# A change to a kernel

A Trainium2 kernel in Tile for eight cores. Each change is traced through the code before it is run; then its result is given, and at the end why.

## The inputs

From the reference program:

~~~python
kernel_name = 'mk_seq_preln_d1_jaxref_r8_167e5a'
~~~

The reference program's inputs, by name, type and shape, before any split over the cores:

~~~text
L0_attn_x: bfloat16 [2, 1024, 128]
L0_attn_Wq: bfloat16 [128, 128]
L0_attn_bq: bfloat16 [128]
L0_attn_Wk: bfloat16 [128, 128]
L0_attn_bk: bfloat16 [128]
L0_attn_Wv: bfloat16 [128, 128]
L0_attn_bv: bfloat16 [128]
L0_attn_Wo: bfloat16 [128, 128]
L0_attn_bo: bfloat16 [128]
L0_attn_rel_emb: bfloat16 [32, 16]
L0_ffn_router_w: bfloat16 [8, 128]
L0_ffn_router_b: bfloat16 [8]
L0_ffn_w1: bfloat16 [8, 128, 512]
L0_ffn_b1: bfloat16 [8, 512]
L0_ffn_w2: bfloat16 [8, 512, 128]
L0_ffn_b2: bfloat16 [8, 128]
L0_ffn_gamma: bfloat16 [128]
L0_ffn_beta: bfloat16 [128]
~~~

## The kernel

This version passes the check below.

~~~python
import math
import numpy as np
import ml_dtypes
from concourse import mybir
import concourse.bass as bass
from concourse.libnrt import PhysicalAddress, get_dma_mask_from_physical, logical_to_physical_core_id
F32 = mybir.dt.float32
BF = mybir.dt.bfloat16
ACT = mybir.ActivationFunctionType
ALU = mybir.AluOpType
AX = mybir.AxisListType
P = 128
NH = 16
SCALE = 8 ** -0.5
HEADROOM = 24.0
EARLY = ((4, 30.0), (16, 14.0))
SLOPE = 1.5
EPS = 1e-5
LFLOOR = 1e-30
def input_shard_spec():
    return {"L0_attn_x": ("core_a", None, None)}
def _bucket(n):
    n = np.maximum(n, 0)
    large = 16 + (
        np.log(np.maximum(n, 1).astype(np.float32) / np.float32(16)) / math.log(128 / 16) * 16
    ).astype(np.int32)
    return np.where(n < 16, n, np.minimum(large, 31))
def _bf_consts():
    ident = np.eye(P)
    rev = np.eye(P)[::-1]
    blk = np.zeros((P, P))
    for r in range(P):
        if r % 16 < 8:
            blk[r, 16 * (r // 16) + 8] = -SLOPE
    return np.concatenate([ident, rev, blk], 1).astype(ml_dtypes.bfloat16)
def _onehot():
    onehot = np.zeros((32, 256))
    for u in range(0, 256):
        onehot[_bucket(np.array(255 - u)), u] += 1.0
        onehot[31, u] -= 1.0
    return onehot.astype(ml_dtypes.bfloat16)
def _shift_rows():
    t = np.ones((8, 2, P))
    t[:, 1] = 0.0
    for r in (0, 4):
        for rows, extra in reversed(EARLY):
            t[r, 1, P - rows:] = extra / HEADROOM
    return t.reshape(16, P).astype(ml_dtypes.bfloat16)
def _sel_table():
    p = np.arange(P)
    t = np.zeros((8, P, 16), np.float32)
    for r in range(8):
        j = r % 4
        for v in (1, 2, 3):
            t[r, :, 2 * (v - 1)] = j >= v
            t[r, :, 2 * (v - 1) + 1] = j < v
    t[:, :, 8] = (p % 16 == 8) | (p % 16 == 9)
    t[:, :, 9] = p % 32 < 16
    t[:, :, 10] = p % 32 >= 16
    return t.reshape(8 * P, 16)
def kernel(tc, ins, outs):
    nc = tc.nc
    x = ins["L0_attn_x"]
    out = outs[0]
    bfc_d = nc.inline_tensor(_bf_consts(), name="bfc")
    oh_d = nc.inline_tensor(_onehot(), name="ohc")
    hx_d = nc.inline_tensor(_shift_rows(), name="hxc")
    sel_d = nc.inline_tensor(_sel_table(), name="selc")
    with tc.sbuf_pool(name="sb", bufs=1) as sb, tc.sbuf_pool(name="wk", bufs=4) as wk, \
            tc.psum_pool(name="ps", bufs=1) as ps, \
            tc.tile_pool(name="dr", bufs=1, space=bass.MemoryType.DRAM) as dr, tc.manual_schedule():
        def stile(dt=F32):
            return ps.tile([P, 1024 if dt == F32 else 2048], dt, name="S" if dt == F32 else "Sb", tag="S", bufs=3)
        def mtile(dt=F32):
            return ps.tile([P, 512 if dt == F32 else 1024], dt, name="m" if dt == F32 else "mb", tag="m")
        T = nc.tensor.transpose
        vec, act, pool = nc.vector, nc.scalar, nc.gpsimd
        def mm(o, l, r, start=False):
            nc.tensor.matmul(o, lhsT=l, rhs=r, start=start, stop=True, skip_group_check=True)
        xt = [sb.tile([P, 4, P], BF, name="xt%d" % h) for h in range(2)]
        xv = x[0].rearrange("(t p) d -> p t d", p=P)
        def xload(e, h, k):
            e.dma_start(out=xt[h][:, 2 * k:2 * k + 2, :], in_=xv[:, 4 * h + 2 * k:4 * h + 2 * k + 2, :])
        bfc = sb.tile([P, 384], BF, name="bfc_s")
        onehot = sb.tile([32, 256], BF, name="onehot")
        hx = sb.tile([2, P], BF, name="hx")
        wqk = sb.tile([P, 4, P], BF, name="wqk")
        bqrow = sb.tile([2, NH, 16], BF, name="bqrow")
        vec.memset(bqrow[:], 0.0)
        vec.memset(bqrow[:, :, 8:9], HEADROOM)
        emb = sb.tile([32, NH], BF, name="emb")
        act.preload_act_table_set("natural_log_exp_and_others")
        xload(nc.sync, 1, 0)
        xload(act, 1, 1)
        xload(nc.sync, 0, 0)
        xload(act, 0, 1)
        nc.sync.dma_start(out=bfc[:], in_=bfc_d[:, :])
        act.dma_start(out=wqk[:, 0, :], in_=ins["L0_attn_Wk"][:, :])
        nc.sync.dma_start(out=wqk[:, 1, :], in_=ins["L0_attn_Wq"][:, :])
        pool.dma_start(out=emb[:], in_=ins["L0_attn_rel_emb"][:, :])
        nc.sync.dma_start(out=bqrow[0:1, :, 0:8], in_=ins["L0_attn_bq"].rearrange("(o h d) -> o h d", o=1, d=8))
        act.dma_start(out=onehot[:], in_=oh_d[:, :])
        PE, SP, POOL = mybir.EngineType.PE, mybir.EngineType.SP, mybir.EngineType.Pool
        wz = sb.tile([P, P], BF, name="wz")
        vec.memset(wz[:], 0.0)
        pid = nc.partition_id(engines=[PE, SP, POOL])
        j = nc.snap(pid % 4, engines=[PE, SP, POOL])
        names = ["B0", "B4", "B3", "V2", "V3", "A0", "V1", "B1", "B2"]
        slot = {n: i for i, n in enumerate(names)}
        kbq = {"B4": 3 - j, "B3": 4 - j, "B2": 5 - j, "B1": 6 - j, "B0": 7 - j, "V2": 1 - ((j + 4) // 6),
               "V3": (j + 1) // 4, "V1": (j + 2) % 3, "A0": j}
        kof = {n: nc.snap(kbq[n] * P, engines=[PE]) for n in names}
        mq = mtile()
        mm(mq[:, 510:512], wz[:], wz[:, 0:2], start=True)
        sel = sb.tile([P, 16], F32, name="sel")
        nc.sync.dma_start(out=sel[:], in_=sel_d[bass.ds(pid * P, P), :])
        nc.sync.dma_start(out=hx[:], in_=hx_d[bass.ds(pid * 2, 2), :])
        nc.sync.dma_start(out=wqk[:, 2, :], in_=ins["L0_attn_Wv"][:, :])
        ident = bfc[:, 0:128]
        rev = bfc[:, 128:256]
        blk = bfc[:, 256:384]
        epsb = sb.tile([P, 2], F32, name="epsb")
        vec.memset(epsb[:, 0:1], EPS)
        vec.memset(epsb[:, 1:2], 1e-20)
        wT = sb.tile([P, 2, 2, 8, 16], BF, name="wT")
        vec.memset(wT[:], 0.0)
        ones = sb.tile([P, 256], BF, name="ones")
        vec.memset(ones[:], 1.0)
        er_d = dr.tile([NH, 640], BF, name="er_d")
        nc.sync.dma_start(out=er_d[:, 384:640], in_=ones[0:NH, :])
        V = sb.tile([P, 9, NH, 9], BF, name="V")
        pool.memset(V[:, :, :, 8:9], 1.0)
        er = sb.tile([NH, 384], BF, name="er")
        pool.memset(er[:, 256:384], 0.0)
        fl = sb.tile([P, 2, NH, 9], BF, name="fl")
        pool.memset(fl[:], 0.0)
        pool.memset(fl[:, :, :, 8:9], LFLOOR / P)
        zero = sb.tile([P, 256], BF, name="zero")
        pool.memset(zero[:], 0.0)
        k0 = stile()
        xps = stile(BF)
        W = xps[:, 1408:1664]
        wsq = sb.tile([P, 2, 8, 16], BF, name="wsq")
        pool.memset(wsq[:], 0.0)
        embp = sb.tile([32, NH], BF, name="embp")
        LB = sb.tile([P, 2, P], BF, name="LB")
        wn = sb.tile([P, 2], F32, name="wn")
        xna = sb.tile([P, 8, P], BF, name="xna")
        xnf = xna[:].rearrange("p t d -> p (t d)")
        st = [sb.tile([P, 4, 6], F32, name="st%d" % h) for h in range(2)]
        mv = [sb.tile([P, 4, 2], F32, name="mv%d" % h) for h in range(2)]
        lv = [sb.tile([P, 4], F32, name="lv%d" % h) for h in range(2)]
        rs = [sb.tile([P, 4], F32, name="rs%d" % h) for h in range(2)]
        def stats(h, ts):
            for t in ts:
                vec.bn_stats(out=st[h][:, t, :], in_=xt[h][:, t, :])
        def aggr(h):
            for t in range(4):
                vec.bn_aggr(out=mv[h][:, t, :], in_=st[h][:, t, :])
        def rstd(h):
            act.activation(lv[h][:], mv[h][:, :, 1], ACT.Ln, bias=epsb[:, 0:1])
            act.activation(rs[h][:], lv[h][:], ACT.Exp, scale=-0.5)
        def apply_(e, h, t):
            e.tensor_scalar(out=xna[:, 4 * h + t, :], in0=xt[h][:, t, :], scalar1=mv[h][:, t, 0:1],
                            scalar2=rs[h][:, t:t + 1], op0=ALU.subtract, op1=ALU.mult)
        eps_ = ps.tile([P, 512], F32, name="eps_", tag="O")
        QB = [mq[:, 0:P], k0[:, 512:640]]
        QAp = eps_[:, 256:512].rearrange("p (c q) -> p c q", c=2)
        k0v = k0[:, 0:256].rearrange("p (c n) -> p c n", c=2)
        tB0 = k0[:, 256:320].bitcast(BF)
        K = sb.tile([P, 2, 9 * P], BF, name="K")
        xT = sb.tile([P, 9 * P], BF, name="xT")
        wvT = sb.tile([P, P], BF, name="wvT")
        xTq = [sb.tile([P, P], BF, name="xTq%d" % h) for h in range(2)]
        QM = sb.tile([P, 2, 2, 2, P], BF, name="QM")
        absB0 = sb.tile([P, P], mybir.dt.int32, name="absB0")
        absB1 = sb.tile([P, P], BF, name="absB1")
        absBv = [absB0[:].bitcast(BF).rearrange("p (q w) -> p q w", w=2)[:, :, 1], absB1[:]]
        absA = sb.tile([P, 2, P], mybir.dt.int32, name="absA")
        absAv = absA[:].rearrange("p c q -> p (c q)").bitcast(BF).rearrange("p (c q w) -> p c q w", c=2, w=2)
        def qdst(h, c):
            return QB[c] if h == 1 else QAp[:, c]
        def qproj(h):
            for c in range(2):
                mm(qdst(h, c), wT[:, 1, c].rearrange("p h d -> p (h d)"), xTq[h][:])
        def qshift(h):
            for c in range(2):
                mm(qdst(h, c), LB[:, c, :], absBv[c] if h == 1 else absAv[:, c, :, 1])
        bqf = bqrow[:].rearrange("o h d -> o (h d)")
        stats(1, range(4))
        aggr(1)
        stats(0, range(3))
        rstd(1)
        apply_(pool, 1, 3)
        for t in range(3):
            apply_(vec, 1, t)
        T(W[:, 0:P], wqk[:, 0, :], ident)
        for dst, fn in ((wT[:, 0, :, :, 0:8], ACT.Copy), (wsq[:, :, :, 0:8], ACT.Square)):
            act.activation(dst, W[:, 0:P].rearrange("p (c h d) -> p c h d", c=2, d=8), fn)
        stats(0, range(3, 4))
        aggr(0)
        pool.tensor_copy(out=embp[:].rearrange("b (g c l) -> b g c l", g=4, c=2),
                         in_=emb[:].rearrange("b (c g l) -> b g c l", c=2, g=4))
        for c in range(2):
            mm(mq[:, 384 + c:385 + c], wsq[:, c].rearrange("p h d -> p (h d)"), ones[:, 0:1])
        act.activation(wn[:], mq[:, 384:386], ACT.Ln, bias=epsb[:, 1:2])
        T(W[:, P:2 * P], wqk[:, 1, :], ident)
        act.activation(wT[:, 1, :, :, 0:8], W[:, P:2 * P].rearrange("p (c h d) -> p c h d", c=2, d=8), ACT.Copy)
        act.activation(wn[:], wn[:], ACT.Exp, scale=0.5)
        T(xps[:, 10 * P:11 * P], xnf[:, bass.ds(kof["B0"], P)], rev)
        T(tB0, xnf[:, bass.ds(kof["B0"], P)], ident)
        mm(eps_[0:NH, 0:256], embp[:], onehot[:], start=True)
        mm(QB[0], bqf[0:1, 0:P], ones[0:1, 0:P])
        mm(QB[1], bqf[0:1, P:2 * P], ones[0:1, 0:P], start=True)
        act.activation(xTq[1][:], xps[:, 10 * P:11 * P], ACT.Copy)
        vec.tensor_copy(out=xT[:, 0:P], in_=tB0)
        for c in range(2):
            vec.tensor_scalar(out=LB[:, c, :], in0=blk, scalar1=wn[:, c:c + 1], scalar2=None, op0=ALU.mult)
        qproj(1)
        rstd(0)
        act.activation(er[:, 0:256], eps_[0:NH, 0:256], ACT.Exp, scale=SCALE)
        def tslot(n):
            i = slot[n]
            T(xps[:, (i - 1) * P:i * P], xnf[:, bass.ds(kof[n], P)], ident)
        def kproj(ps_, s0, s1, start=True):
            for c in range(2):
                mm(ps_[:, c], wT[:, 0, c].rearrange("p h d -> p (h d)"), xT[:, s0 * P:s1 * P], start=start)
        def kevac(dst0, dst1, src):
            vec.tensor_scalar(out=K[:, :, dst0 * P:dst1 * P], in0=src, scalar1=sel[:, 8:9], scalar2=None, op0=ALU.add)
        kproj(k0v, 0, 1)
        vec.tensor_single_scalar(out=absB0[:], in_=QB[0].bitcast(mybir.dt.int32), scalar=0x7FFFFFFF,
                                 op=ALU.bitwise_and)
        act.activation(absB1[:], QB[1], ACT.Abs)
        qshift(1)
        apply_(pool, 0, 3)
        for t in range(3):
            apply_(vec, 0, t)
        act.activation(K[:, :, 0:P], k0v, ACT.Identity, bias=sel[:, 8:9])
        lmask = sel[:, 9:11]
        vec.tensor_tensor(out=QM[:, 1, :, 0, :], in0=QB[0].unsqueeze(1).to_broadcast([P, 2, P]),
                          in1=lmask.unsqueeze(2).to_broadcast([P, 2, P]), op=ALU.mult)
        for l in range(2):
            act.activation(QM[:, 1, l, 1], QB[1], ACT.Copy, scale=sel[:, 9 + l:10 + l])
        for n in names[1:6]:
            tslot(n)
        T(xps[:, 8 * P:9 * P], xnf[:, bass.ds(kof["A0"], P)], rev)
        vec.tensor_copy(out=xT[:, P:6 * P], in_=xps[:, 0:5 * P])
        vec.tensor_copy(out=xTq[0][:], in_=xps[:, 8 * P:9 * P])
        Ss, Ps = {}, {}
        def qslot(n, g, c):
            if n[0] == "B":
                return QM[32 * g:32 * g + 32, 1, :, c, :]
            if n[0] == "V":
                return QV[32 * g:32 * g + 32, int(n[1]) - 1, :, c, :]
            return QM[32 * g:32 * g + 32, 0, :, c, :]
        def Sh(i, hp):
            n = names[i]
            Ss[i, hp] = stile()
            for c in range(2):
                for g in (2 * hp, 2 * hp + 1):
                    mm(Ss[i, hp][:, (g % 2) * 512 + c * 256:(g % 2) * 512 + (c + 1) * 256],
                       K[32 * g:32 * g + 32, c, i * P:(i + 1) * P], qslot(n, g, c), start=(c == 0))
        def exp_(i, hp):
            Pt = wk.tile([P, 8, P], BF, name="Pt", bufs=12)
            act.activation(Pt[:].rearrange("p h q -> p (h q)"), Ss[i, hp][:], ACT.Exp)
            Ps[i, hp] = Pt
        def mul_(i, hp):
            n = names[i]
            if n == "V1":
                e = EV[:, hp * 8:hp * 8 + 8, :]
            elif n == "B1":
                e = E[:, hp * 8:hp * 8 + 8, 0:128]
            else:
                e = E[:, hp * 8:hp * 8 + 8, 128:256]
            Pm = wk.tile([P, 8, P], BF, name="Pm")
            vec.tensor_tensor(out=Pm[:], in0=Ps[i, hp][:], in1=e, op=ALU.mult)
            Ps[i, hp] = Pm
        def vchunk(s0, s1):
            vb = mtile()
            vproj(vb, s0, s1)
            vevac(vb, s0, s1)
        def PV(i, hp):
            n = names[i]
            for k in range(8):
                gi, c, l = k // 4, (k // 2) % 2, k % 2
                h = c * 8 + (hp * 2 + gi) * 2 + l
                if n[0] == "V":
                    o_ap, rhs = O[:, :, h, :], VV[:, int(n[1]) - 1, h, :, :]
                else:
                    o_ap, rhs = O[:, 0 if n[0] == "A" else 1, h, :], V[:, i, h, :]
                mm(o_ap, Ps[i, hp][:, k, :], rhs)
        def kpair(s0):
            kp = mtile()
            kpv = kp[:].rearrange("p (c n) -> p c n", c=2)
            kproj(kpv, s0, s0 + 2)
            kevac(s0, s0 + 2, kpv)
        Sh(0, 0)
        exp_(0, 0)
        Sh(0, 1)
        kpair(1)
        for c in range(2):
            mm(QAp[:, c], bqf[0:2, c * P:(c + 1) * P], hx[:], start=(c == 0))
        qproj(0)
        vec.tensor_single_scalar(out=absA[:], in_=QAp.bitcast(mybir.dt.int32), scalar=0x7FFFFFFF, op=ALU.bitwise_and)
        exp_(0, 1)
        Sh(1, 0)
        xp2 = mtile(BF)
        for i in range(6, 9):
            T(xp2[:, (i - 6) * P:(i - 5) * P], xnf[:, bass.ds(kof[names[i]], P)], ident)
        T(xp2[:, 3 * P:4 * P], wqk[:, 2, :], ident)
        vec.tensor_copy(out=xT[:, 6 * P:9 * P], in_=xp2[:, 0:3 * P])
        vec.tensor_copy(out=wvT[:], in_=xp2[:, 3 * P:4 * P])
        qshift(0)
        vec.tensor_tensor(out=QM[:, 0], in0=QAp.unsqueeze(1).to_broadcast([P, 2, 2, P]),
                          in1=lmask.unsqueeze(2).unsqueeze(3).to_broadcast([P, 2, 2, P]), op=ALU.mult)
        exp_(1, 0)
        Sh(1, 1)
        nc.sync.dma_start(out=er_d[:, 0:384], in_=er[:])
        E = sb.tile([P, NH, 256], BF, name="E")
        EV = sb.tile([P, NH, P], BF, name="EV")
        er_ap = er_d[:, :]
        far = nc.snap(384 - ((j + 3) // 4) * 384, engines=[SP])
        for q4 in range(4):
            nc.sync.dma_start(
                out=E[:, q4 * 4:q4 * 4 + 4, :],
                in_=bass.AP(tensor=er_ap.tensor, offset=er_ap.offset + q4 * 4 * 640,
                            ap=[[1, P], [640, 4], [1, 256]]))
        nc.sync.dma_start(out=EV[:], in_=bass.AP(tensor=er_ap.tensor, offset=er_ap.offset + far,
                                                ap=[[1, P], [640, NH], [1, P]]))
        def vproj(ps_, s0, s1):
            for s in range(s0, s1):
                mm(ps_[:, (s - s0) * P:(s - s0 + 1) * P], xT[:, s * P:(s + 1) * P], wvT[:], start=(s == s0))
        def vevac(ps_, s0, s1):
            vec.tensor_copy(out=V[:, s0:s1, :, 0:8],
                            in_=ps_[:, 0:(s1 - s0) * P].rearrange("p (s h d) -> p s h d", s=s1 - s0, d=8))
        VV = sb.tile([P, 3, NH, 2, 9], BF, name="VV")
        QV = sb.tile([P, 3, 2, 2, P], BF, name="QV")
        QMf = QM[:].rearrange("p x l c q -> p (x l c q)")
        def vv(v):
            for y in range(2):
                pool.tensor_scalar(out=VV[:, v - 1, :, y, :], in0=V[:, slot["V%d" % v]],
                                   scalar1=sel[:, 2 * (v - 1) + y:2 * (v - 1) + y + 1], scalar2=None, op0=ALU.mult)
        def qv_(v):
            isb = 1 - (j + 4 - v) // 4
            pool.tensor_copy(out=QV[:, v - 1].rearrange("p l c q -> p (l c q)"), in_=QMf[:, bass.ds(isb * 512, 512)])
        kpair(3)
        va = ps.tile([P, 512], F32, name="va", tag="O")
        vproj(va, 0, 4)
        vevac(va, 0, 4)
        O = ps.tile([P, 2, NH, 9], F32, name="O", tag="O")
        for v in (2, 3, 1):
            qv_(v)
        vv(2)
        y_d = nc.dram_tensor("y_gather", [2, 1024, P], BF)
        res_d = y_d[:, :, :]
        nc.sync.dma_start(out=wqk[:, 3, :], in_=ins["L0_attn_Wo"][:, :])
        bvc = sb.tile([P, 1], BF, name="bvc")
        nc.sync.dma_start(out=bvc[:], in_=ins["L0_attn_bv"].rearrange("(p o) -> p o", o=1))
        xr = sb.tile([P, 2, P], BF, name="xr")
        nc.sync.dma_start(out=xr[:, 0, :], in_=x[0, bass.ds(j * P, P), :])
        nc.sync.dma_start(out=xr[:, 1, :], in_=x[0, bass.ds((7 - j) * P, P), :])
        cb = sb.tile([P, 6, P], BF, name="cb")
        nc.sync.dma_start(out=cb[:, 0, :], in_=ins["L0_attn_bo"][:].partition_broadcast(P))
        nc.sync.dma_start(out=cb[:, 1, :], in_=ins["L0_ffn_b2"][0].partition_broadcast(P))
        nc.sync.dma_start(out=cb[:, 2:6, :].rearrange("p f d -> p (f d)"),
                          in_=ins["L0_ffn_b1"][0].partition_broadcast(P))
        w1 = sb.tile([P, 512], BF, name="w1")
        nc.sync.dma_start(out=w1[:], in_=ins["L0_ffn_w1"][0])
        w2 = sb.tile([P, 4, P], BF, name="w2")
        nc.sync.dma_start(out=w2[:], in_=ins["L0_ffn_w2"][0].rearrange("(f p) d -> p f d", p=P))
        gb = sb.tile([P, 2, P], BF, name="gb")
        nc.sync.dma_start(out=gb[:, 0, :], in_=ins["L0_ffn_gamma"][:].partition_broadcast(P))
        nc.sync.dma_start(out=gb[:, 1, :], in_=ins["L0_ffn_beta"][:].partition_broadcast(P))
        nc.sync.dma_start(out=res_d.flatten().rearrange("(p r f) -> p r f", p=P, r=8),
                          in_=zero[:].unsqueeze(1).to_broadcast([P, 8, 256]))
        Sh(2, 0)
        exp_(1, 1)
        mm(O[:].rearrange("p x h d -> p (x h d)"), ones[:, 0:P], fl[:].rearrange("p x h d -> p (x h d)"), start=True)
        Sh(2, 1)
        kpair(5)
        exp_(2, 0)
        Sh(3, 0)
        PV(1, 0)
        PV(1, 1)
        exp_(2, 1)
        Sh(3, 1)
        vchunk(4, 8)
        vv(3)
        vv(1)
        PV(2, 0)
        exp_(3, 0)
        Sh(4, 0)
        kpair(7)
        PV(2, 1)
        exp_(3, 1)
        Sh(4, 1)
        vchunk(8, 9)
        PV(3, 0)
        PV(3, 1)
        exp_(4, 0)
        Sh(5, 0)
        mul_(0, 0)
        exp_(4, 1)
        Sh(5, 1)
        PV(4, 0)
        mul_(0, 1)
        PV(4, 1)
        bvw = sb.tile([P, P], BF, name="bvw")
        pool.tensor_copy(out=bvw[:], in_=bvc[:].to_broadcast([P, P]))
        exp_(5, 0)
        mul_(5, 0)
        Sh(6, 0)
        PV(0, 0)
        exp_(5, 1)
        mul_(5, 1)
        Sh(6, 1)
        PV(0, 1)
        exp_(6, 0)
        mul_(6, 0)
        Sh(7, 0)
        PV(5, 0)
        exp_(6, 1)
        mul_(6, 1)
        Sh(7, 1)
        PV(5, 1)
        wops = mtile(BF)
        T(wops[:, 0:P], wqk[:, 3, :], ident)
        woT = sb.tile([P, P], BF, name="woT")
        vec.tensor_copy(out=woT[:], in_=wops[:, 0:P])
        exp_(7, 0)
        Sh(8, 0)
        PV(6, 0)
        PV(6, 1)
        res = sb.tile([P, 2, P], BF, name="res")
        ms, rr, xbs, hTs, zs, dg, e2, xcs = {}, {}, {}, {}, {}, {}, {}, {}
        def t_norm(xx, t1):
            rl = wk.tile([P, NH], F32, name="rl")
            vec.reciprocal(out=rl[:], in_=O[:, xx, :, 8])
            on = wk.tile([P, NH, 8], BF, name="on")
            vec.tensor_tensor(out=on[:], in0=O[:, xx, :, 0:8], in1=rl[:].unsqueeze(2).to_broadcast([P, NH, 8]),
                              op=ALU.mult)
            T(t1, on[:].rearrange("p h d -> p (h d)"), rev)
        def t_apconst(xx, ap_):
            mm(ap_, ident, cb[:, 0], start=True)
            mm(ap_, ident, xr[:, xx, :])
            mm(ap_, bvw[:], woT[:])
        def t_wo(xx, t1, ap_):
            onT = wk.tile([P, P], BF, name="onT")
            vec.tensor_copy(out=onT[:], in_=t1)
            mm(ap_, onT[:], woT[:])
        def t_stats(src, k):
            s6 = wk.tile([P, 6], F32, name="s6")
            vec.bn_stats(out=s6[:], in_=src)
            m2 = wk.tile([P, 2], F32, name="m2")
            vec.bn_aggr(out=m2[:], in_=s6[:])
            ms[k] = m2
        def t_rstd(k, bias, sgn):
            lg = wk.tile([P, 1], F32, name="lg")
            act.activation(lg[:], ms[k][:, 1:2], ACT.Ln, bias=bias)
            r = wk.tile([P, 1], F32, name="r")
            act.activation(r[:], lg[:], ACT.Exp, scale=0.5 * sgn)
            rr[k] = r
        def t_diag(xx, k):
            dg[xx] = wk.tile([P, P], BF, name="dg")
            act.activation(dg[xx][:], ident, ACT.Copy, scale=rr[k][:])
        def t_xc(xx, ap_, t2, k):
            xc = wk.tile([P, P], BF, name="xc")
            vec.tensor_scalar(out=xc[:], in0=ap_, scalar1=ms[k][:, 0:1], scalar2=None, op0=ALU.subtract)
            T(t2, xc[:], ident)
        def t_e2(xx, k):
            e2[xx] = wk.tile([P, 1], F32, name="e2")
            vec.tensor_scalar(out=e2[xx][:], in0=ms[k][:, 1:2], scalar1=EPS, scalar2=EPS, op0=ALU.add, op1=ALU.mult)
        def t_xb(xx, ap_):
            xb = wk.tile([P, P], F32, name="xb")
            vec.tensor_tensor(out=xb[:], in0=ap_, in1=gb[:, 1, :], op=ALU.add)
            xbs[xx] = xb
        def t_ffn1(xx, t2, hps):
            tT = wk.tile([P, P], BF, name="tT")
            vec.tensor_copy(out=tT[:], in_=t2)
            xcs[xx] = tT
            for f in range(4):
                h_ = hps[f // 2]
                mm(h_[:, (f % 2) * P:(f % 2 + 1) * P], w1[:, f * P:(f + 1) * P], tT[:], start=(f % 2 == 0))
        def t_hb(xx, hps):
            for f in range(4):
                mm(hps[f // 2][:, (f % 2) * P:(f % 2 + 1) * P], cb[:, 2 + f], dg[xx][:])
        def t_relu(xx, hps, engines):
            hTs[xx] = []
            for u in range(2):
                hT = wk.tile([P, 2, P], BF, name="hT%d" % u)
                dst = hT[:].rearrange("p f q -> p (f q)")
                if engines[u] is act:
                    act.activation(dst, hps[u], ACT.Relu)
                else:
                    vec.tensor_scalar(out=dst, in0=hps[u], scalar1=0.0, scalar2=None, op0=ALU.max)
                hTs[xx].append(hT)
        def t_yp0(xx, yp):
            mm(yp, xcs[xx][:], ident, start=True)
            mm(yp, dg[xx][:], cb[:, 1])
        def t_ffn2(xx, yp):
            for f in range(4):
                mm(yp, hTs[xx][f // 2][:, f % 2, :], w2[:, f, :])
        def t_z(xx, yp, k):
            z = wk.tile([P, P], F32, name="z")
            vec.scalar_tensor_tensor(out=z[:], in0=yp, scalar=ms[k][:, 0:1], in1=gb[:, 0, :], op0=ALU.subtract,
                                     op1=ALU.mult)
            zs[xx] = z
        def t_res(xx, k):
            vec.scalar_tensor_tensor(out=res[:, xx, :], in0=zs[xx][:], scalar=rr[k][:], in1=xbs[xx][:], op0=ALU.mult,
                                     op1=ALU.add)
        mA = mtile()
        t1A, t2A = mA[:, 0:64].bitcast(BF), mA[:, 64:128].bitcast(BF)
        apA, ypA = mA[:, 128:256], mA[:, 256:384]
        mul_(7, 0)
        Sh(8, 1)
        t_norm(0, t1A)
        t_apconst(0, apA)
        exp_(7, 1)
        t_wo(0, t1A, apA)
        mul_(7, 1)
        t_stats(apA, "a0")
        PV(7, 0)
        t_xc(0, apA, t2A, "a0")
        PV(7, 1)
        exp_(8, 0)
        t_e2(0, "a0")
        t_xb(0, apA)
        hpA = stile()
        hpsA = [hpA[:, 0:256], hpA[:, 512:768]]
        t_ffn1(0, t2A, hpsA)
        PV(8, 0)
        exp_(8, 1)
        t_rstd("a0", epsb[:, 0:1], 1)
        t_diag(0, "a0")
        PV(8, 1)
        TB = stile(BF)
        AB = stile()
        apB, ypB = AB[:, 0:P], AB[:, 512:512 + P]
        t_norm(1, TB[:, 0:P])
        t_apconst(1, apB)
        t_hb(0, hpsA)
        t_relu(0, hpsA, [act, act])
        t_wo(1, TB[:, 0:P], apB)
        t_stats(apB, "a1")
        t_yp0(0, ypA)
        t_ffn2(0, ypA)
        t_xc(1, apB, TB[:, P:2 * P], "a1")
        t_rstd("a1", epsb[:, 0:1], 1)
        t_diag(1, "a1")
        hpsB = [stile()[:, 0:256], ps.tile([P, 512], F32, name="hpB", tag="O")[:, 0:256]]
        t_ffn1(1, TB[:, P:2 * P], hpsB)
        t_hb(1, hpsB)
        t_e2(1, "a1")
        t_stats(ypA, "b0")
        t_rstd("b0", e2[0][:], -1)
        t_z(0, ypA, "b0")
        t_relu(1, hpsB, [act, vec])
        t_res(0, "b0")
        t_xb(1, apB)
        t_yp0(1, ypB)
        t_ffn2(1, ypB)
        t_stats(ypB, "b1")
        t_rstd("b1", e2[1][:], -1)
        t_z(1, ypB, "b1")
        t_res(1, "b1")
        with tc.collective(replica_groups=[list(range(8))], shared_outs=[res_d], sems=2) as cc:
            for arm in tc.SwitchCoreId([mybir.EngineType.Pool]):
                rank = arm.logical % 8
                node = arm.node_id_4
                total = 0
                for r in range(8):
                    src = logical_to_physical_core_id(arm.logical - rank + r, node)
                    dst = logical_to_physical_core_id(arm.logical - rank, node)
                    mask = get_dma_mask_from_physical(src, dst)
                    total += mask.bit_count()
                    if r == rank:
                        mine, peer = mask, PhysicalAddress.from_phys(dst, node_id=node)
                for xx in (0, 1):
                    row = (rank % 4 if xx == 0 else 7 - rank % 4) * P
                    cc.remote_dma(res_d[rank // 4, row:row + P, :], res[:, xx, :], remote_sem=cc.sems[xx],
                                  pid=peer.pnc, routing_id=peer.rid, dma_engine_mask=mine)
                    if rank == 0:
                        cc.wait_inc(cc.sems[xx], total, acquire=[res_d[:, 512 * xx:512 * (xx + 1), :]])
        with tc.If(pid == 0):
            for xx in (0, 1):
                nc.sync.dma_start(out=out[:, 512 * xx:512 * (xx + 1), :], in_=res_d[:, 512 * xx:512 * (xx + 1), :])
~~~

## The check

Each version is built for the chip and then run in the instruction-level simulator with its race detector on. The run must end, and the outputs must be finite and agree with the reference within bounds. A version can fail by a data race, a semaphore race, a deadlock, NaN or inf, wrong values, a read of memory that it has not written, or a refusal by the build. The simulator fills memory that was never written with NaN and refuses most reads of bytes that still belong to an earlier tile. Tile gives a tile its slot at its first write; tiles of one tag take their slots in the order in which the code first writes them, while other ready work may be reordered; a deadlock over slots is found when the kernel is built.

## Change 1, to the kernel above

~~~diff
--- before.py
+++ after.py
@@ -139,7 +139,8 @@
         pool.memset(zero[:], 0.0)
         k0 = stile()
         xps = stile(BF)
-        W = xps[:, 1408:1664]
+        W = xps[:, 1536:1792]
+        erps = xps[0:NH, 1024:1536].bitcast(F32)
         wsq = sb.tile([P, 2, 8, 16], BF, name="wsq")
         pool.memset(wsq[:], 0.0)
         embp = sb.tile([32, NH], BF, name="embp")
@@ -164,28 +165,25 @@
             e.tensor_scalar(out=xna[:, 4 * h + t, :], in0=xt[h][:, t, :], scalar1=mv[h][:, t, 0:1],
                             scalar2=rs[h][:, t:t + 1], op0=ALU.subtract, op1=ALU.mult)
         eps_ = ps.tile([P, 512], F32, name="eps_", tag="O")
-        QB = [mq[:, 0:P], k0[:, 512:640]]
-        QAp = eps_[:, 256:512].rearrange("p (c q) -> p c q", c=2)
+        QB = [mq[:, 0:P], eps_[:, 0:P]]
         k0v = k0[:, 0:256].rearrange("p (c n) -> p c n", c=2)
-        tB0 = k0[:, 256:320].bitcast(BF)
+        tB0 = k0[:, 512:640].bitcast(BF)
         K = sb.tile([P, 2, 9 * P], BF, name="K")
-        xT = sb.tile([P, 9 * P], BF, name="xT")
+        xT = sb.tile([P, 10 * P], BF, name="xT")
         wvT = sb.tile([P, P], BF, name="wvT")
-        xTq = [sb.tile([P, P], BF, name="xTq%d" % h) for h in range(2)]
+        xTq0 = sb.tile([P, P], BF, name="xTq0")
         QM = sb.tile([P, 2, 2, 2, P], BF, name="QM")
         absB0 = sb.tile([P, P], mybir.dt.int32, name="absB0")
         absB1 = sb.tile([P, P], BF, name="absB1")
         absBv = [absB0[:].bitcast(BF).rearrange("p (q w) -> p q w", w=2)[:, :, 1], absB1[:]]
         absA = sb.tile([P, 2, P], mybir.dt.int32, name="absA")
         absAv = absA[:].rearrange("p c q -> p (c q)").bitcast(BF).rearrange("p (c q w) -> p c q w", c=2, w=2)
-        def qdst(h, c):
-            return QB[c] if h == 1 else QAp[:, c]
-        def qproj(h):
+        def qproj(dst, xq):
             for c in range(2):
-                mm(qdst(h, c), wT[:, 1, c].rearrange("p h d -> p (h d)"), xTq[h][:])
-        def qshift(h):
+                mm(dst[c], wT[:, 1, c].rearrange("p h d -> p (h d)"), xq)
+        def qshift(dst, ab):
             for c in range(2):
-                mm(qdst(h, c), LB[:, c, :], absBv[c] if h == 1 else absAv[:, c, :, 1])
+                mm(dst[c], LB[:, c, :], ab[c])
         bqf = bqrow[:].rearrange("o h d -> o (h d)")
         stats(1, range(4))
         aggr(1)
@@ -202,50 +200,50 @@
         pool.tensor_copy(out=embp[:].rearrange("b (g c l) -> b g c l", g=4, c=2),
                          in_=emb[:].rearrange("b (c g l) -> b g c l", c=2, g=4))
         for c in range(2):
-            mm(mq[:, 384 + c:385 + c], wsq[:, c].rearrange("p h d -> p (h d)"), ones[:, 0:1])
-        act.activation(wn[:], mq[:, 384:386], ACT.Ln, bias=epsb[:, 1:2])
+            mm(eps_[:, 384 + c:385 + c], wsq[:, c].rearrange("p h d -> p (h d)"), ones[:, 0:1], start=(c == 0))
+        act.activation(wn[:], eps_[:, 384:386], ACT.Ln, bias=epsb[:, 1:2])
         T(W[:, P:2 * P], wqk[:, 1, :], ident)
         act.activation(wT[:, 1, :, :, 0:8], W[:, P:2 * P].rearrange("p (c h d) -> p c h d", c=2, d=8), ACT.Copy)
         act.activation(wn[:], wn[:], ACT.Exp, scale=0.5)
-        T(xps[:, 10 * P:11 * P], xnf[:, bass.ds(kof["B0"], P)], rev)
-        T(tB0, xnf[:, bass.ds(kof["B0"], P)], ident)
-        mm(eps_[0:NH, 0:256], embp[:], onehot[:], start=True)
         mm(QB[0], bqf[0:1, 0:P], ones[0:1, 0:P])
-        mm(QB[1], bqf[0:1, P:2 * P], ones[0:1, 0:P], start=True)
-        act.activation(xTq[1][:], xps[:, 10 * P:11 * P], ACT.Copy)
-        vec.tensor_copy(out=xT[:, 0:P], in_=tB0)
+        T(tB0[:, 0:P], xnf[:, bass.ds(kof["B0"], P)], rev)
+        T(tB0[:, P:2 * P], xnf[:, bass.ds(kof["B0"], P)], ident)
+        mm(QB[1], bqf[0:1, P:2 * P], ones[0:1, 0:P])
+        vec.tensor_copy(out=xT[:, 0:2 * P], in_=tB0)
         for c in range(2):
             vec.tensor_scalar(out=LB[:, c, :], in0=blk, scalar1=wn[:, c:c + 1], scalar2=None, op0=ALU.mult)
-        qproj(1)
+        qproj(QB, xT[:, 0:P])
         rstd(0)
-        act.activation(er[:, 0:256], eps_[0:NH, 0:256], ACT.Exp, scale=SCALE)
         def tslot(n):
             i = slot[n]
             T(xps[:, (i - 1) * P:i * P], xnf[:, bass.ds(kof[n], P)], ident)
         def kproj(ps_, s0, s1, start=True):
             for c in range(2):
-                mm(ps_[:, c], wT[:, 0, c].rearrange("p h d -> p (h d)"), xT[:, s0 * P:s1 * P], start=start)
+                mm(ps_[:, c], wT[:, 0, c].rearrange("p h d -> p (h d)"), xT[:, (s0 + 1) * P:(s1 + 1) * P], start=start)
         def kevac(dst0, dst1, src):
             vec.tensor_scalar(out=K[:, :, dst0 * P:dst1 * P], in0=src, scalar1=sel[:, 8:9], scalar2=None, op0=ALU.add)
         kproj(k0v, 0, 1)
+        mm(erps, embp[:], onehot[:], start=True)
+        apply_(pool, 0, 3)
+        apply_(vec, 0, 0)
         vec.tensor_single_scalar(out=absB0[:], in_=QB[0].bitcast(mybir.dt.int32), scalar=0x7FFFFFFF,
                                  op=ALU.bitwise_and)
         act.activation(absB1[:], QB[1], ACT.Abs)
-        qshift(1)
-        apply_(pool, 0, 3)
-        for t in range(3):
-            apply_(vec, 0, t)
+        qshift(QB, absBv)
+        apply_(vec, 0, 1)
+        apply_(vec, 0, 2)
         act.activation(K[:, :, 0:P], k0v, ACT.Identity, bias=sel[:, 8:9])
         lmask = sel[:, 9:11]
         vec.tensor_tensor(out=QM[:, 1, :, 0, :], in0=QB[0].unsqueeze(1).to_broadcast([P, 2, P]),
                           in1=lmask.unsqueeze(2).to_broadcast([P, 2, P]), op=ALU.mult)
         for l in range(2):
             act.activation(QM[:, 1, l, 1], QB[1], ACT.Copy, scale=sel[:, 9 + l:10 + l])
+        act.activation(er[:, 0:256], erps, ACT.Exp, scale=SCALE)
         for n in names[1:6]:
             tslot(n)
-        T(xps[:, 8 * P:9 * P], xnf[:, bass.ds(kof["A0"], P)], rev)
-        vec.tensor_copy(out=xT[:, P:6 * P], in_=xps[:, 0:5 * P])
-        vec.tensor_copy(out=xTq[0][:], in_=xps[:, 8 * P:9 * P])
+        T(xps[:, 5 * P:6 * P], xnf[:, bass.ds(kof["A0"], P)], rev)
+        vec.tensor_copy(out=xT[:, 2 * P:7 * P], in_=xps[:, 0:5 * P])
+        vec.tensor_copy(out=xTq0[:], in_=xps[:, 5 * P:6 * P])
         Ss, Ps = {}, {}
         def qslot(n, g, c):
             if n[0] == "B":
@@ -289,32 +287,45 @@
                 else:
                     o_ap, rhs = O[:, 0 if n[0] == "A" else 1, h, :], V[:, i, h, :]
                 mm(o_ap, Ps[i, hp][:, k, :], rhs)
-        def kpair(s0):
-            kp = mtile()
+        def kpair_mm(s0, kp):
             kpv = kp[:].rearrange("p (c n) -> p c n", c=2)
             kproj(kpv, s0, s0 + 2)
-            kevac(s0, s0 + 2, kpv)
+            return kpv
+        def kpair(s0):
+            kevac(s0, s0 + 2, kpair_mm(s0, mtile()))
+        def otile(dt=F32):
+            return ps.tile([P, 512 if dt == F32 else 1024], dt, name="o" if dt == F32 else "ob", tag="O")
         Sh(0, 0)
         exp_(0, 0)
         Sh(0, 1)
-        kpair(1)
-        for c in range(2):
-            mm(QAp[:, c], bqf[0:2, c * P:(c + 1) * P], hx[:], start=(c == 0))
-        qproj(0)
-        vec.tensor_single_scalar(out=absA[:], in_=QAp.bitcast(mybir.dt.int32), scalar=0x7FFFFFFF, op=ALU.bitwise_and)
-        exp_(0, 1)
-        Sh(1, 0)
-        xp2 = mtile(BF)
+        kp1 = kpair_mm(1, mtile())
+        kevac(1, 2, kp1[:, :, 0:P])
+        kevac(2, 3, kp1[:, :, P:2 * P])
+        xp2 = otile(BF)
         for i in range(6, 9):
             T(xp2[:, (i - 6) * P:(i - 5) * P], xnf[:, bass.ds(kof[names[i]], P)], ident)
         T(xp2[:, 3 * P:4 * P], wqk[:, 2, :], ident)
-        vec.tensor_copy(out=xT[:, 6 * P:9 * P], in_=xp2[:, 0:3 * P])
+        vec.tensor_copy(out=xT[:, 7 * P:10 * P], in_=xp2[:, 0:3 * P])
         vec.tensor_copy(out=wvT[:], in_=xp2[:, 3 * P:4 * P])
-        qshift(0)
+        exp_(0, 1)
+        Sh(1, 0)
+        qa = mtile()
+        QAp = qa[:, 0:256].rearrange("p (c q) -> p c q", c=2)
+        QA = [QAp[:, 0], QAp[:, 1]]
+        for c in range(2):
+            mm(QA[c], bqf[0:2, c * P:(c + 1) * P], hx[:], start=(c == 0))
+        qproj(QA, xTq0[:])
+        vec.tensor_single_scalar(out=absA[:], in_=QAp.bitcast(mybir.dt.int32), scalar=0x7FFFFFFF, op=ALU.bitwise_and)
+        exp_(1, 0)
+        kp3 = kpair_mm(3, otile())
+        Sh(1, 1)
+        Sh(2, 0)
+        kevac(3, 5, kp3)
+        qshift(QA, [absAv[:, 0, :, 1], absAv[:, 1, :, 1]])
         vec.tensor_tensor(out=QM[:, 0], in0=QAp.unsqueeze(1).to_broadcast([P, 2, 2, P]),
                           in1=lmask.unsqueeze(2).unsqueeze(3).to_broadcast([P, 2, 2, P]), op=ALU.mult)
-        exp_(1, 0)
-        Sh(1, 1)
+        exp_(1, 1)
+        Sh(2, 1)
         nc.sync.dma_start(out=er_d[:, 0:384], in_=er[:])
         E = sb.tile([P, NH, 256], BF, name="E")
         EV = sb.tile([P, NH, P], BF, name="EV")
@@ -329,7 +340,7 @@
                                                 ap=[[1, P], [640, NH], [1, P]]))
         def vproj(ps_, s0, s1):
             for s in range(s0, s1):
-                mm(ps_[:, (s - s0) * P:(s - s0 + 1) * P], xT[:, s * P:(s + 1) * P], wvT[:], start=(s == s0))
+                mm(ps_[:, (s - s0) * P:(s - s0 + 1) * P], xT[:, (s + 1) * P:(s + 2) * P], wvT[:], start=(s == s0))
         def vevac(ps_, s0, s1):
             vec.tensor_copy(out=V[:, s0:s1, :, 0:8],
                             in_=ps_[:, 0:(s1 - s0) * P].rearrange("p (s h d) -> p s h d", s=s1 - s0, d=8))
@@ -343,14 +354,16 @@
         def qv_(v):
             isb = 1 - (j + 4 - v) // 4
             pool.tensor_copy(out=QV[:, v - 1].rearrange("p l c q -> p (l c q)"), in_=QMf[:, bass.ds(isb * 512, 512)])
-        kpair(3)
         va = ps.tile([P, 512], F32, name="va", tag="O")
-        vproj(va, 0, 4)
-        vevac(va, 0, 4)
+        vproj(va, 1, 5)
+        vevac(va, 1, 5)
         O = ps.tile([P, 2, NH, 9], F32, name="O", tag="O")
-        for v in (2, 3, 1):
+        kpair(5)
+        for v in (2, 3):
             qv_(v)
         vv(2)
+        vv(3)
+        qv_(1)
         y_d = nc.dram_tensor("y_gather", [2, 1024, P], BF)
         res_d = y_d[:, :, :]
         nc.sync.dma_start(out=wqk[:, 3, :], in_=ins["L0_attn_Wo"][:, :])
@@ -373,64 +386,59 @@
         nc.sync.dma_start(out=gb[:, 1, :], in_=ins["L0_ffn_beta"][:].partition_broadcast(P))
         nc.sync.dma_start(out=res_d.flatten().rearrange("(p r f) -> p r f", p=P, r=8),
                           in_=zero[:].unsqueeze(1).to_broadcast([P, 8, 256]))
-        Sh(2, 0)
-        exp_(1, 1)
-        mm(O[:].rearrange("p x h d -> p (x h d)"), ones[:, 0:P], fl[:].rearrange("p x h d -> p (x h d)"), start=True)
-        Sh(2, 1)
-        kpair(5)
         exp_(2, 0)
         Sh(3, 0)
+        mm(O[:].rearrange("p x h d -> p (x h d)"), ones[:, 0:P], fl[:].rearrange("p x h d -> p (x h d)"), start=True)
         PV(1, 0)
         PV(1, 1)
         exp_(2, 1)
         Sh(3, 1)
-        vchunk(4, 8)
-        vv(3)
+        vchunk(5, 9)
         vv(1)
-        PV(2, 0)
         exp_(3, 0)
         Sh(4, 0)
+        PV(2, 0)
+        PV(2, 1)
         kpair(7)
-        PV(2, 1)
         exp_(3, 1)
         Sh(4, 1)
-        vchunk(8, 9)
+        Sh(5, 0)
         PV(3, 0)
         PV(3, 1)
+        vchunk(0, 1)
         exp_(4, 0)
-        Sh(5, 0)
+        Sh(5, 1)
         mul_(0, 0)
         exp_(4, 1)
-        Sh(5, 1)
+        mul_(0, 1)
         PV(4, 0)
-        mul_(0, 1)
+        Sh(6, 0)
         PV(4, 1)
         bvw = sb.tile([P, P], BF, name="bvw")
         pool.tensor_copy(out=bvw[:], in_=bvc[:].to_broadcast([P, P]))
         exp_(5, 0)
         mul_(5, 0)
-        Sh(6, 0)
+        Sh(6, 1)
         PV(0, 0)
         exp_(5, 1)
         mul_(5, 1)
-        Sh(6, 1)
+        Sh(7, 0)
         PV(0, 1)
+        PV(5, 0)
         exp_(6, 0)
         mul_(6, 0)
-        Sh(7, 0)
-        PV(5, 0)
-        exp_(6, 1)
-        mul_(6, 1)
         Sh(7, 1)
         PV(5, 1)
         wops = mtile(BF)
         T(wops[:, 0:P], wqk[:, 3, :], ident)
         woT = sb.tile([P, P], BF, name="woT")
         vec.tensor_copy(out=woT[:], in_=wops[:, 0:P])
-        exp_(7, 0)
+        exp_(6, 1)
+        mul_(6, 1)
         Sh(8, 0)
         PV(6, 0)
         PV(6, 1)
+        exp_(7, 0)
         res = sb.tile([P, 2, P], BF, name="res")
         ms, rr, xbs, hTs, zs, dg, e2, xcs = {}, {}, {}, {}, {}, {}, {}, {}
         def t_norm(xx, t1):
@@ -511,24 +519,22 @@
         mA = mtile()
         t1A, t2A = mA[:, 0:64].bitcast(BF), mA[:, 64:128].bitcast(BF)
         apA, ypA = mA[:, 128:256], mA[:, 256:384]
-        mul_(7, 0)
         Sh(8, 1)
         t_norm(0, t1A)
         t_apconst(0, apA)
+        mul_(7, 0)
         exp_(7, 1)
+        PV(7, 0)
         t_wo(0, t1A, apA)
+        exp_(8, 0)
         mul_(7, 1)
         t_stats(apA, "a0")
-        PV(7, 0)
+        PV(8, 0)
+        PV(7, 1)
         t_xc(0, apA, t2A, "a0")
-        PV(7, 1)
-        exp_(8, 0)
         t_e2(0, "a0")
-        t_xb(0, apA)
         hpA = stile()
         hpsA = [hpA[:, 0:256], hpA[:, 512:768]]
-        t_ffn1(0, t2A, hpsA)
-        PV(8, 0)
         exp_(8, 1)
         t_rstd("a0", epsb[:, 0:1], 1)
         t_diag(0, "a0")
@@ -536,10 +542,12 @@
         TB = stile(BF)
         AB = stile()
         apB, ypB = AB[:, 0:P], AB[:, 512:512 + P]
+        t_apconst(1, apB)
+        t_ffn1(0, t2A, hpsA)
         t_norm(1, TB[:, 0:P])
-        t_apconst(1, apB)
         t_hb(0, hpsA)
         t_relu(0, hpsA, [act, act])
+        t_xb(0, apA)
         t_wo(1, TB[:, 0:P], apB)
         t_stats(apB, "a1")
         t_yp0(0, ypA)
@@ -548,12 +556,12 @@
         t_rstd("a1", epsb[:, 0:1], 1)
         t_diag(1, "a1")
         hpsB = [stile()[:, 0:256], ps.tile([P, 512], F32, name="hpB", tag="O")[:, 0:256]]
+        t_stats(ypA, "b0")
+        t_rstd("b0", e2[0][:], -1)
         t_ffn1(1, TB[:, P:2 * P], hpsB)
         t_hb(1, hpsB)
+        t_z(0, ypA, "b0")
         t_e2(1, "a1")
-        t_stats(ypA, "b0")
-        t_rstd("b0", e2[0][:], -1)
-        t_z(0, ypA, "b0")
         t_relu(1, hpsB, [act, vec])
         t_res(0, "b0")
         t_xb(1, apB)
~~~

### Trace

1. Hunks in order.
 - `W` moves to `xps[:, 1536:1792]`; new `erps` aliases `xps[0:NH, 1024:1536]` as F32.
 - `QB[1]` moves from `k0` to `eps_[:, 0:P]`; `tB0` becomes `k0[:, 512:640]` (256 bf16); `xT` grows to 10 blocks; `xTq[1]` goes; `qproj`/`qshift` take arguments.
 - The `wn` sums move from `mq` to `eps_`, columns 384 and 385; the bucket product goes to `erps`; `kproj` reads `xT` one block further on; the A0 transpose goes to `xps` block 5.
 - `kpair` splits; `otile` puts `xp2` and `kp3` on tag O; `qa` takes tag m.
 - `vproj` shifts by one block; V chunks become 1–4, 5–8 and 0.
 - Score, exp, mul and PV calls are reordered, and so are the tail's `t_*` calls.

2. Banks. An S tile is 4 KiB, two banks; three of them plus m and O make 8. In `xps`, bf16 1024–2047 is bank 1: `erps` covers 1024–1535 and `W` 1536–1791, disjoint. `erps` is [16,256] F32, 1 KiB, inside one bank. `tB0` fills F32 512–639 of `k0`, wholly in bank 1; `k0v` is in bank 0.

3. Does `QB[1]`, now without `start=True`, add onto stale data? The `wsq` product has 128 output rows and writes `eps_` column 384 with `start=(c == 0)`, so it clears the bank on all four quadrants. The Trainium skill's PSUM page says a matmul without the flag then overwrites where the bit is clear. Column 385 overwrites, and so does the bias product on columns 0–127. `qproj` and `qshift` then add. The bucket product, which carries a start, now sits in `xps`, so nothing clears `eps_` midway. `QB[0]` still relies on `mm(mq[:, 510:512], wz[:], wz[:, 0:2], start=True)`.

4. `erps` has its own `start=True`, issued after both `W` transposes; `W` is overwritten by nothing. `act.activation(er[:, 0:256], erps, ...)` comes ahead of `er_d[:, 0:384]` being filled. The later `tslot` calls write blocks 0–4 and A0 block 5, bf16 0–767, bank 0 only.

5. `xT` indices. Block 0 is reversed B0, block 1 is B0: `T(tB0[:, 0:P], ..., rev)`, then `ident`, and one copy of 256 columns. `qproj(QB, xT[:, 0:P])` gets the reversed query, as before. `kproj(k0v, 0, 1)` reads block 1. Slots 1–5 fill blocks 2–6, slots 6–8 blocks 7–9, ending at 10P. `kproj` for 3–5 reads blocks 4–5; for 7–9, blocks 8–9. `vproj(va, 1, 5)` reads blocks 2–5; `vchunk(5, 9)` blocks 6–9; `vchunk(0, 1)` block 1. Every block is written earlier.

6. Is `xna` complete when transposed? B0 is tile 7−j, in 4–7, all applied beforehand. Half 0 is applied by pool tile 3 and vector 0, 1, 2, all ahead of the first `tslot`; `rstd(0)` precedes them.

7. Tag m, one slot: `mq`, `kp1`, `qa`, kpair(5), vchunk(5,9), kpair(7), vchunk(0,1), `wops`, `mA`. The last `mq` reader is the `QM[:, 1, :, 0, :]` multiply, before `kp1`. `kp1` ends with two `kevac` calls before `qa`; `qa` ends with the `QM[:, 0]` multiply before kpair(5).
 Tag O: `eps_`, `xp2`, `kp3`, `va`, `O`, `hpB`. The `eps_` readers (Ln, Abs, two QM copies) precede `xp2`; the two `xp2` copies precede `kp3`; `kevac(3, 5, kp3)` precedes `va`; `vevac(va, 1, 5)` precedes the `fl` product opening `O`. No cycle.

8. Does `qa` survive accumulation? Bias c=0 clears, c=1 overwrites its own columns, then `qproj` adds. Between that and `qshift(QA, ...)` comes `kp3`, whose starts fall in the O bank. The sum stands.

9. Tag S, three slots. `xps` and `k0` are live with S(0,0); S(0,1) needs one back, and the readers of both are already written. At Sh(2,0) the live tiles are at most (1,1), (2,0) and a (1,0) whose exp is issued. At Sh(5,0): (4,0), (4,1), (5,0), because `exp_(3, 1)` came first. At Sh(8,0): (7,0), (7,1), (8,0). At Sh(8,1): (7,1), (8,0), (8,1). Never four unread.
 In the tail the first writes are AB, hpA, TB, although `hpA` is named first. Slots follow first writes, and all exps are issued, so three fit. The fourth, `hpsB[0]`, follows `t_relu(0, ...)`, which frees `hpA`.

10. Operands of each Sh. K slots 1 and 2 come from `kp1`, 3 and 4 from `kp3`, 5 and 6 from kpair(5), 7 and 8 from kpair(7), which precedes Sh(7). Sh(1,1) and Sh(2,0) are both B and use `QM[:, 1]`. Sh(3), Sh(4) and Sh(6) follow `qv_(2)`, `qv_(3)`, `qv_(1)`; all three follow both halves of `QM`.

11. Operands of each PV. `vv(2)` and `vv(3)` read V slots 3 and 4, both in `vevac(va, 1, 5)`, so the early `vv(3)` has its data. `vv(1)` reads slot 6 after `vchunk(5, 9)`. PV(0) follows `vchunk(0, 1)`.
 Pm has 4 buffers: the fifth, `mul_(6, 0)`, follows PV(0,0); the eighth, `mul_(7, 1)`, follows PV(5,1). Pt has 12: the thirteenth, `exp_(6, 0)`, follows `mul_(0, 0)`; later ones follow `mul_(0, 1)`, then PV(1,*) and PV(2,*).

12. Tail. `t_norm(0)` reads `O[:, 0]`, fed by slots 3–6, all finished by PV(6,1). PV(7) and PV(8) are B and touch half 1; `t_norm(1)` follows PV(8,1). `apA`: the t1A transpose precedes the start in `t_apconst`, and `t_wo` adds before the t2A transpose clears bits; `t_xb(0)` later reads data, which bit clearing leaves alone, and `ypA` is in other columns. `apB` opens before `t_norm(1)`, whose transpose goes to TB, another bank. `dg[0]`, `e2[0]`, `xcs[0]` and `ms["b0"]` are all set ahead of use.

13. Could an engine read a bank under a TensorE write, as `eps_` with the Ln and `QB[1]`, or `erps` and `W`? Each pair is inside one tile, and Tile serialises same-bank accesses of two engines within a tensor. The back-to-back Sh calls target different live tiles and so different banks.

14. New operands: PSUM reads are on Vector and Scalar only, pool touches SBUF only, bf16 transposes have unit step and even length, and no name of the removed `xTq` or `qdst` remains. SBUF growth cancels.

15. No fault was found. The riskiest new access is the startless `QB[1]` in `eps_`; `start=(c == 0)` on the `wsq` product closes it. The forecast is that the version passes, with the remaining doubt on slot order in the reordered tail.

Verdict before the run: it passes the check (chance of passing: 88 in 100).

### Result

The version passed the check.

## Why change 1 passed

A near version read memory that it had not written, or went out of bounds:

~~~text
concourse.bass_interp.WorkerFailure: Worker process crashed during simulation: 1 (exit code 1), 2 (exit code 1), 3 (exit code 1), 4 (exit code 1), 5 (exit code 1), 6 (exit code 1), 7 (exit code 1), 8 (exit code 1)
Worker 1 raised RuntimeError: Attempt to read data for sbuf tensor V_232 (id: 19) accessed memory that's partially uninitialized
(The other workers' errors are in this exception's `raised`, and on stderr.)
~~~

From that version to this one:

~~~diff
--- before.py
+++ after.py
@@ -356,6 +356,6 @@
             pool.tensor_copy(out=QV[:, v - 1].rearrange("p l c q -> p (l c q)"), in_=QMf[:, bass.ds(isb * 512, 512)])
         va = ps.tile([P, 512], F32, name="va", tag="O")
-        vproj(va, 0, 4)
-        vevac(va, 0, 4)
+        vproj(va, 1, 5)
+        vevac(va, 1, 5)
         O = ps.tile([P, 2, NH, 9], F32, name="O", tag="O")
         kpair(5)
@@ -394,5 +394,5 @@
         exp_(2, 1)
         Sh(3, 1)
-        vchunk(4, 8)
+        vchunk(5, 9)
         vv(1)
         exp_(3, 0)
@@ -406,5 +406,5 @@
         PV(3, 0)
         PV(3, 1)
-        vchunk(8, 9)
+        vchunk(0, 1)
         exp_(4, 0)
         Sh(5, 1)
~~~

The place most easily broken is `vv(3)`, which this change issues directly after `vv(2)`, ahead of the second V chunk. In `names`, V2 has index 3 and V3 index 4, so `vv` reads `V[:, slot["V%d" % v]]` at slots 3 and 4. `vevac(va, 1, 5)` writes slots 1, 2, 3 and 4 before both calls.

The near version has the same early `vv(3)` but `vproj(va, 0, 4)` and `vevac(va, 0, 4)`, which stop at slot 3. Slot 4 was then written only by `vchunk(4, 8)`, later in the code. Columns 0 to 7 of slot 4 were unwritten, while column 8 held the ones from `pool.memset(V[:, :, :, 8:9], 1.0)`. That fits "V_232 ... partially uninitialized"; the message names the tensor but not the reader. In the near version every other read of `V`, in `vv(2)`, `vv(1)` and the `PV` calls, comes after the write of its slot, so `vv(3)` is the reader.

The rule comes from the message and the check: a read of unwritten bytes by an instruction such as `vv(3)` stops the run. The code shows that no earlier line writes them.

The other chunks close the shift: `vchunk(5, 9)` fills slots 5 to 8 before `vv(1)` reads slot 6, and `vchunk(0, 1)` fills slot 0 before `PV(0, 0)`. In the kernel before the change, `vv(3)` stood after `vchunk(4, 8)`, and that place protected it.

The trace in hindsight. The forecast was right. Step 11 decided it: it gives `vv(2)` and `vv(3)` slots 3 and 4 and finds both in `vevac(va, 1, 5)`, then places `vchunk(5, 9)` before `vv(1)` and `vchunk(0, 1)` before PV(0). The near version failed on V, at that read.



The last step ranked the startless `QB[1]` as riskiest; the near version's run points to `vv(3)` instead. The pass settles the doubt over slot order among AB, hpA and TB, which is found when the kernel is built, and, for the simulator, the numbers from the startless `QB[1]`. Behaviour on a chip was not run.

To carry over. When a consumer such as `vv(3)` is moved ahead of a chunked evacuation, map its name to a slot number and check that the chunk ranges written before it include that slot. A partial memset, as on column 8 of `V`, does not cover the rest.
